# A change to a kernel

A Trainium2 kernel in raw Bass. Each change is traced through the code before it is run; then its result is given, and at the end why.

## The inputs

From the reference program:

~~~python
kernel_name = 'mk_adj_resnorm_d1_adj_r2_9a4d7a'
_drawn_inputs = setup_inputs
def setup_inputs(seed: int=0):
    np.random.seed(seed)
    _w = jnp.asarray
    def _rec_inputs():
        import jax
        import jax.numpy as jnp
        _gk = jax.random.key(seed)
        x = -0.0005207 + 1.001 * jax.random.normal(jax.random.fold_in(_gk, 1), (8, 1024, 64), jnp.float32)
        _a = jax.random.bernoulli(jax.random.fold_in(_gk, 2), 0.0078125, (1024, 1024))
        _a = jnp.logical_or(_a, jnp.swapaxes(_a, -1, -2))
        _a = jnp.logical_or(_a, jnp.eye(1024, dtype=bool))
        _af = _a.astype(jnp.float32)
        _af = _af * jax.random.uniform(jax.random.fold_in(_gk, 3), (1024, 1024), jnp.float32, 0.05, 1)
        adj = _af
        return (x, adj)
    x, adj = _rec_inputs()
    def _L0_gnn_setup():
        import jax, jax.numpy as jnp
        import numpy as np
        B, N, C_IN, C_OUT = (16, 1024, 64, 64)
        key = jax.random.key(seed)
        ks = jax.random.split(key, 7)
        scale = 1.0 / np.sqrt(C_IN)
        return {'x': jax.random.normal(ks[0], (B, N, C_IN), dtype=jnp.float32), 'adj': jax.random.uniform(ks[1], (N, N), dtype=jnp.float32), 'Wq': jax.random.normal(ks[2], (C_OUT, C_IN), dtype=jnp.float32) * scale, 'bq': jax.random.normal(ks[3], (C_OUT,), dtype=jnp.float32) * scale, 'Wk': jax.random.normal(ks[4], (C_OUT, C_IN), dtype=jnp.float32) * scale, 'bk': jax.random.normal(ks[5], (C_OUT,), dtype=jnp.float32) * scale, 'Wv': jax.random.normal(ks[6], (C_OUT, C_IN), dtype=jnp.float32) * scale}
    _L0_gnn_all = _L0_gnn_setup()
    _L0_gnn_in = {k: v for k, v in _L0_gnn_all.items() if k in ('Wq', 'bq', 'Wk', 'bk', 'Wv')}
    del _L0_gnn_all
    return {'x': x, 'adj': adj, 'L0_gnn_Wq': _L0_gnn_in['Wq'], 'L0_gnn_bq': _L0_gnn_in['bq'], 'L0_gnn_Wk': _L0_gnn_in['Wk'], 'L0_gnn_bk': _L0_gnn_in['bk'], 'L0_gnn_Wv': _L0_gnn_in['Wv']}
def setup_inputs(seed=0):
    import zlib
    import numpy as np
    out = dict(_drawn_inputs(seed))
    spreads = {}
    factors = {}
    for name, (base, spread) in spreads.items():
        noise = np.random.default_rng([zlib.crc32(name.encode()), seed]).standard_normal(out[name].shape)
        drawn = base * np.exp(spread * noise) if base else spread * noise
        out[name] = jnp.asarray(drawn.astype(out[name].dtype))
    for name, factor in factors.items():
        out[name] = (out[name] * factor).astype(out[name].dtype)
    return out
~~~

## The kernel

This version passes the check below.

~~~python
from contextlib import ExitStack
import concourse.bass as bass
from concourse import mybir
F32 = mybir.dt.float32
F32R = mybir.dt.float32r
ALU = mybir.AluOpType
ACT = mybir.ActivationFunctionType
AX_X = mybir.AxisListType.X
B, N, C = 8, 1024, 64
P = 128
NCH = N // P
BANK = 512
HALVES = N // BANK
STEPS = NCH // 2
EPS = 1e-5
SCORE_BUFS = 2
Y_BANKS = 2
RAW_ADJ = 2
ADJ_BUFS = 2
HEAD = 2
LOOPED = B - HEAD - 2
LAST = B - 1
HALF_K = NCH // HALVES
def bits(ap):
    return ap.bitcast(F32)
def gnn_resnorm_kernel(nc: bass.Bass, xT, xn, adjT, w_all, out):
    ctx = ExitStack()
    with ctx:
        def sb(name, shape, dt=F32):
            return ctx.enter_context(nc.sbuf_tensor(name, shape, dt))
        def pb(name, shape):
            return ctx.enter_context(nc.psum_tensor(name, shape, F32))
        def sem(name):
            return ctx.enter_context(nc.semaphore(name))
        weights = sb("weights", [P, 2 * P + 1])
        w_raw = weights[:, 0:P]
        wv = weights[:, P:2 * P]
        bias = weights[:, 2 * P:2 * P + 1]
        w_high = sb("w_high", [P, P], F32R)
        w_low = sb("w_low", [P, P], F32R)
        x_raw = sb("x_raw", [P, N])
        x_split = sb("x_split", [P, N], F32R)
        q_high = sb("q_high", [P, 2, N], F32R)
        q_low = sb("q_low", [P, 2, N], F32R)
        k_split = sb("k_split", [P, 2, N], F32R)
        x_nodes = sb("x_nodes", [P, NCH, B * C])
        xn_high = sb("xn_high", [P, NCH, B * C], F32R)
        xn_low = sb("xn_low", [P, NCH, B * C], F32R)
        adj_raw = sb("adj_raw", [P, RAW_ADJ, NCH * P])
        adj_high = sb("adj_high", [P, ADJ_BUFS, NCH * P], F32R)
        adj_low = sb("adj_low", [P, ADJ_BUFS, NCH * P], F32R)
        ax = sb("ax", [P, NCH, B * C])
        ax_scaled = sb("ax_scaled", [P, 2, NCH, C])
        probs = sb("probs", [P, 2, NCH, N])
        neg_max = sb("neg_max", [P, 2, NCH])
        sums = sb("sums", [P, 2, NCH])
        recip = sb("recip", [P, 2, NCH])
        agg = sb("agg", [P, N])
        y = sb("y", [P, NCH, C])
        cent = sb("cent", [P, NCH, C])
        normed = sb("normed", [P, NCH, C])
        stats = sb("stats", [P, NCH, 6])
        moments = sb("moments", [P, NCH, 2])
        var_eps = sb("var_eps", [P, NCH])
        rstd = sb("rstd", [P, NCH])
        neg_half = sb("neg_half", [P, NCH])
        start_mark = sb("start_mark", [P, 16])
        scores = [pb(f"scores{i}", [P, N]) for i in range(SCORE_BUFS)]
        acc = pb("acc", [P, N])
        misc = pb("misc", [P, N])
        xn_split = [sem(f"xn_split{i}") for i in range(4)]
        first_adj_split = sem("first_adj_split")
        last_divided = sem("last_divided")
        last_aggregated = [sem(f"last_aggregated{i}") for i in range(HALVES)]
        last_copied = [sem(f"last_copied{i}") for i in range(HALVES)]
        last_mixed = [sem(f"last_mixed{i}") for i in range(HALVES)]
        last_added = [sem(f"last_added{i}") for i in range(HALVES)]
        last_stats = [sem(f"last_stats{i}") for i in range(HALVES)]
        last_moments = [sem(f"last_moments{i}") for i in range(HALVES)]
        last_var = [sem(f"last_var{i}") for i in range(HALVES)]
        last_deviation = [sem(f"last_deviation{i}") for i in range(HALVES)]
        last_rstd = [sem(f"last_rstd{i}") for i in range(HALVES)]
        last_centered = [sem(f"last_centered{i}") for i in range(HALVES)]
        last_normalized = [sem(f"last_normalized{i}") for i in range(HALVES)]
        w_landed = sem("w_landed")
        x_landed = sem("x_landed")
        xn_landed = [sem(f"xn_landed{i}") for i in range(4)]
        adj_landed = [sem(f"adj_landed{i}") for i in range(RAW_ADJ)]
        q_doubled = [sem(f"q_doubled{i}") for i in range(2)]
        out_stored = sem("out_stored")
        projected = sem("projected")
        scores_ready = sem("scores_ready")
        ax_ready = sem("ax_ready")
        aggregated = sem("aggregated")
        mixed = sem("mixed")
        w_rounded = sem("w_rounded")
        x_rounded = sem("x_rounded")
        xn_rounded = [sem(f"xn_rounded{i}") for i in range(4)]
        adj_rounded = sem("adj_rounded")
        q_rounded = sem("q_rounded")
        k_rounded = sem("k_rounded")
        exp_done = sem("exp_done")
        agg_copied = sem("agg_copied")
        w_split = sem("w_split")
        q_split = sem("q_split")
        k_split_done = sem("k_split_done")
        max_done = sem("max_done")
        ax_copied = sem("ax_copied")
        recip_done = sem("recip_done")
        residual_added = sem("residual_added")
        stats_done = sem("stats_done")
        moments_done = sem("moments_done")
        var_done = sem("var_done")
        rstd_done = sem("rstd_done")
        constant_set = sem("constant_set")
        x_split_done = sem("x_split_done")
        adj_split = sem("adj_split")
        ax_divided = sem("ax_divided")
        centered = sem("centered")
        normalized = sem("normalized")
        XN_PARTS = len(xn_landed)
        XN_K = NCH // XN_PARTS
        FROM_ONE = (k_split_done, residual_added, agg_copied, scores_ready, mixed, centered,
                    aggregated, normalized, out_stored)
        def after(count):
            return count + 1
        def exp_count(batch, chunks):
            return batch * NCH + (chunks + SCORE_BUFS)
        def ax_count(group):
            return group + (1 + Y_BANKS)
        def half_k(h):
            return slice(h * HALF_K, (h + 1) * HALF_K)
        block = ctx.enter_context(nc.Block())
        @block.sync
        def _(sp):
            def load_x(batch):
                for half in range(2):
                    sp.dma_start(x_raw[half * C:(half + 1) * C, :], xT[batch]).then_inc(x_landed, 16)
            def load_adj(j):
                if j == RAW_ADJ:
                    sp.wait_ge(first_adj_split, 1)
                if j > RAW_ADJ:
                    sp.wait_ge(adj_split, j - RAW_ADJ)
                sp.dma_start(adj_raw[:, j % RAW_ADJ, :], adjT[j]).then_inc(adj_landed[j % RAW_ADJ], 16)
            load_x(0)
            load_adj(0)
            for part in range(XN_PARTS):
                ks = slice(part * XN_K, (part + 1) * XN_K)
                sp.dma_start(x_nodes[:, ks, :], xn[:, ks, :]).then_inc(xn_landed[part], 16)
            def double_q(batch, par):
                sp.wait_ge(q_rounded, batch * HALVES + HALVES)
                sp.dma_start(bits(q_high[C:P, par, :]), bits(q_high[0:C, par, :])).then_inc(q_doubled[par], 16)
                sp.wait_ge(q_split, batch * HALVES + HALVES)
                sp.dma_start(bits(q_low[C:P, par, :]), bits(q_low[0:C, par, :])).then_inc(q_doubled[par], 16)
            load_adj(1)
            double_q(0, 0)
            sp.wait_ge(x_split_done, 1)
            load_x(1)
            load_adj(2)
            sp.wait_ge(x_split_done, 2)
            load_x(2)
            double_q(1, 1)
            for j in range(3, 6):
                load_adj(j)
            sp.wait_ge(x_split_done, 3)
            load_x(3)
            load_adj(6)
            double_q(2, 0)
            load_adj(7)
            def store(b):
                sp.wait_ge(normalized, after(b + 1))
                sp.dma_start(out[b], normed[:, :, :]).then_inc(out_stored, 16)
            with sp.Fori(0, LOOPED // 2) as i:
                for par in range(2):
                    b = i * 2 + par
                    sp.wait_ge(x_split_done, b + HEAD + 2)
                    load_x(b + HEAD + 2)
                    double_q(b + HEAD + 1, 1 - par)
                    store(b)
            for b in range(LOOPED, LAST):
                if b + HEAD + 1 < B:
                    double_q(b + HEAD + 1, 1 - b % 2)
                store(b)
            for h in range(HALVES):
                sp.wait_ge(last_normalized[h], 1)
                sp.dma_start(out[LAST][:, h * HALF_K * C:(h + 1) * HALF_K * C],
                             normed[:, half_k(h), :]).then_inc(out_stored, 16)
            sp.wait_ge(out_stored, after(16 * (LAST + HALVES)))
        @block.tensor
        def _(pe):
            def project(batch):
                pe.wait_ge(x_split_done, batch + 1)
                pe.wait_ge(k_split_done, after(batch * HALVES))
                for h in range(HALVES):
                    cols = slice(h * BANK, (h + 1) * BANK)
                    nc.tensor.matmul(misc[:, cols], w_high[:, :], x_split[:, cols],
                                     start=True, stop=False)
                    nc.tensor.matmul(misc[:, cols], w_low[:, :], x_split[:, cols],
                                     start=False, stop=True).then_inc(projected, 1)
            def score(batch, par, u):
                if u == 0:
                    pe.wait_ge(q_doubled[par], (batch - par) * 16 + 32)
                    pe.wait_ge(k_split_done, after(batch * HALVES + HALVES))
                for s in range(2):
                    j = 2 * u + s
                    pe.wait_ge(exp_done, exp_count(batch, j + 1 - SCORE_BUFS))
                    for h in range(HALVES):
                        cols = slice(h * BANK, (h + 1) * BANK)
                        keys = k_split[:, par, j * P:(j + 1) * P]
                        nc.tensor.matmul(scores[s][:, cols], keys, q_high[:, par, cols],
                                         start=True, stop=False)
                        last = nc.tensor.matmul(scores[s][:, cols], keys, q_low[:, par, cols],
                                                start=False, stop=True)
                    last.then_inc(scores_ready, 1)
            def adj_times_x(group, u):
                if group == 0:
                    pe.wait_ge(first_adj_split, 1)
                else:
                    pe.wait_ge(adj_split, group)
                pe.wait_ge(ax_copied, group + 1)
                rows = acc[:, (u % Y_BANKS) * BANK:(u % Y_BANKS + 1) * BANK]
                a, b = adj_high[:, u % ADJ_BUFS, :], adj_low[:, u % ADJ_BUFS, :]
                for k in range(NCH):
                    if group == 0 and k % XN_K == 0:
                        pe.wait_ge(xn_split[k // XN_K], 1)
                    ms = slice(k * P, (k + 1) * P)
                    nc.tensor.matmul(rows, a[:, ms], xn_high[:, k, :], start=(k == 0), stop=False)
                    nc.tensor.matmul(rows, a[:, ms], xn_low[:, k, :], start=False, stop=False)
                    last = nc.tensor.matmul(rows, b[:, ms], xn_high[:, k, :], start=False,
                                            stop=(k == NCH - 1))
                last.then_inc(ax_ready, 1)
            def aggregate(b, par, u, into):
                if u == 0:
                    if into is acc:
                        pe.wait_ge(ax_divided, b + 1)
                    else:
                        pe.wait_ge(last_divided, 1)
                    pe.wait_ge(exp_done, exp_count(b, NCH))
                    if into is acc:
                        pe.wait_ge(agg_copied, after(b))
                for h in range(HALVES):
                    for s in range(2):
                        last = nc.tensor.matmul(
                            into[s * C:(s + 1) * C, h * BANK:(h + 1) * BANK],
                            ax_scaled[:, par, 2 * u + s, :],
                            probs[:, par, 2 * u + s, h * BANK:(h + 1) * BANK],
                            start=(u == 0), stop=(u == STEPS - 1))
                    if into is not acc and u == STEPS - 1:
                        last.then_inc(last_aggregated[h], 1)
                if into is acc:
                    last.then_inc(aggregated, 1)
            def mix(ks, done):
                for k in ks:
                    last = nc.tensor.matmul(misc[:, k * P:k * P + C], agg[:, k * P:(k + 1) * P],
                                            wv[:, 0:C], start=True, stop=True)
                last.then_inc(done, 1)
            pe.wait_ge(w_split, 1)
            project(0)
            for b in range(HEAD):
                for u in range(STEPS):
                    adj_times_x(b * STEPS + u, u)
                    if u == 0:
                        project(b + 1)
                    score(b, b, u)
            pe.wait_ge(ax_copied, ax_count(NCH - 1))
            def batch(b, par, scoring, projecting):
                for u in range(STEPS):
                    aggregate(b, par, u, acc)
                    if projecting and u == 0:
                        pe.wait_ge(residual_added, after(b))
                        project(b + HEAD + 1)
                    if scoring:
                        score(b + HEAD, par, u)
                if projecting:
                    pe.wait_ge(k_split_done, after((b + HEAD + 2) * HALVES))
                else:
                    pe.wait_ge(residual_added, after(b))
                pe.wait_ge(agg_copied, after(b + 1))
                mix(range(NCH), mixed)
            with pe.Fori(0, LOOPED // 2) as i:
                for par in range(2):
                    batch(i * 2 + par, par, True, True)
            for b in range(LOOPED, LAST - 1):
                batch(b, b % 2, b + HEAD < B, b + HEAD + 1 < B)
            for u in range(STEPS):
                aggregate(LAST - 1, (LAST - 1) % 2, u, acc)
            for u in range(STEPS):
                aggregate(LAST, LAST % 2, u, scores[0])
                if u == 1:
                    pe.wait_ge(residual_added, after(LAST - 1))
                    pe.wait_ge(agg_copied, after(LAST))
                    mix(range(NCH), mixed)
            pe.wait_ge(residual_added, after(LAST))
            for h in range(HALVES):
                pe.wait_ge(last_copied[h], 1)
                mix(range(h * HALF_K, (h + 1) * HALF_K), last_mixed[h])
        @block.scalar
        def _(act):
            act.dma_start(weights[:, :], w_all).then_inc(w_landed, 16)
            def round_x(batch):
                act.wait_ge(x_landed, batch * 32 + 32)
                if not isinstance(batch, int) or batch > 0:
                    act.wait_ge(projected, batch * HALVES)
                nc.scalar.activation(x_split[:, :], x_raw[:, :], ACT.Copy).then_inc(x_rounded, 1)
            def round_q(batch, par):
                for h in range(HALVES):
                    cols = slice(h * BANK, (h + 1) * BANK)
                    act.wait_ge(projected, batch * HALVES + (h + 1))
                    if not isinstance(batch, int) or batch > 1:
                        act.wait_ge(scores_ready, after((batch - 1) * NCH))
                    nc.scalar.activation(q_high[0:C, par, cols], misc[0:C, cols], ACT.Identity,
                                         bias=bias[0:C, :]).then_inc(q_rounded, 1)
            def round_k(batch, par):
                for h in range(HALVES):
                    cols = slice(h * BANK, (h + 1) * BANK)
                    act.wait_ge(projected, batch * HALVES + (h + 1))
                    nc.scalar.activation(k_split[C:P, par, cols], misc[C:P, cols], ACT.Identity,
                                         bias=bias[C:P, :]).then_inc(k_rounded, 1)
            def round_xn(part):
                act.wait_ge(xn_landed[part], 16)
                ks = slice(part * XN_K, (part + 1) * XN_K)
                nc.scalar.activation(xn_high[:, ks, :], x_nodes[:, ks, :], ACT.Copy).then_inc(xn_rounded[part], 1)
            def round_adj(group):
                act.wait_ge(adj_landed[group % RAW_ADJ], 16 * (group // RAW_ADJ + 1))
                act.wait_ge(ax_copied, group + 1)
                nc.scalar.activation(adj_high[:, group % ADJ_BUFS, :], adj_raw[:, group % RAW_ADJ, :],
                                     ACT.Copy).then_inc(adj_rounded, 1)
            def exps(batch, par, u, aggregating=None):
                if aggregating is not None:
                    act.wait_ge(aggregated, after(aggregating * STEPS + (u + 1)))
                for s in range(2):
                    j = 2 * u + s
                    act.wait_ge(max_done, batch * NCH + (j + 1))
                    nc.scalar.activation(probs[:, par, j, :], scores[s][:, :], ACT.Exp,
                                         bias=neg_max[:, par, j:j + 1],
                                         accum_out=sums[:, par, j:j + 1]).then_inc(exp_done, 1)
            act.wait_ge(w_landed, 16)
            nc.scalar.activation(w_high[:, :], w_raw, ACT.Copy).then_inc(w_rounded, 1)
            round_x(0)
            round_adj(0)
            round_xn(0)
            round_q(0, 0)
            round_xn(2)
            round_xn(3)
            round_k(0, 0)
            round_adj(1)
            round_x(1)
            for b in range(HEAD):
                for u in range(STEPS):
                    if b * STEPS + u + 2 < NCH:
                        round_adj(b * STEPS + u + 2)
                    if u == 0:
                        round_q(b + 1, (b + 1) % 2)
                    if u == 1:
                        round_k(b + 1, (b + 1) % 2)
                    if u == 2:
                        round_x(b + 2)
                    exps(b, b, u)
            def batch(b, par, scoring, projecting, splitting):
                for u in range(STEPS):
                    if u == STEPS - 1:
                        act.wait_ge(aggregated, after(b * STEPS + STEPS))
                        act.wait_ge(mixed, after(b))
                        nc.scalar.activation(agg[:, :], acc[:, :], ACT.Copy).then_inc(agg_copied, 1)
                    if projecting and u == 0:
                        round_q(b + HEAD + 1, 1 - par)
                    if projecting and u == 1:
                        round_k(b + HEAD + 1, 1 - par)
                    if splitting and u == 3:
                        round_x(b + HEAD + 2)
                    if scoring:
                        exps(b + HEAD, par, u, b)
            with act.Fori(0, LOOPED // 2) as i:
                for par in range(2):
                    batch(i * 2 + par, par, True, True, True)
            for b in range(LOOPED, LAST):
                batch(b, b % 2, b + HEAD < B, b + HEAD + 1 < B, b + HEAD + 2 < B)
            act.wait_ge(last_aggregated[0], 1)
            act.wait_ge(mixed, after(LAST))
            nc.scalar.activation(agg[:, 0:BANK], scores[0][:, 0:BANK], ACT.Copy).then_inc(last_copied[0], 1)
            for h in range(HALVES):
                act.wait_ge(last_var[h], 1)
                nc.scalar.activation(rstd[:, half_k(h)], var_eps[:, half_k(h)],
                                     ACT.Sqrt).then_inc(last_deviation[h], 1)
        @block.vector
        def _(dve):
            starts = [exp_done] * SCORE_BUFS + [ax_copied] * Y_BANKS + list(FROM_ONE)
            for n, semaphore in enumerate(starts):
                nc.vector.memset(start_mark[:, n:n + 1], 0.0).then_inc(semaphore, 1)
            def split_q(batch, par):
                for h in range(HALVES):
                    cols = slice(h * BANK, (h + 1) * BANK)
                    dve.wait_ge(q_rounded, batch * HALVES + (h + 1))
                    nc.vector.scalar_tensor_tensor(
                        out=q_low[0:C, par, cols], in0=misc[0:C, cols], scalar=bias[0:C, :],
                        in1=bits(q_high[0:C, par, cols]), op0=ALU.add, op1=ALU.subtract).then_inc(q_split, 1)
            def split_k(batch, par):
                for h in range(HALVES):
                    cols = slice(h * BANK, (h + 1) * BANK)
                    dve.wait_ge(k_rounded, batch * HALVES + (h + 1))
                    nc.vector.scalar_tensor_tensor(
                        out=k_split[0:C, par, cols], in0=misc[C:P, cols], scalar=bias[C:P, :],
                        in1=bits(k_split[C:P, par, cols]), op0=ALU.add, op1=ALU.subtract).then_inc(k_split_done, 1)
            def maxima(batch, par, u):
                for s in range(2):
                    j = 2 * u + s
                    dve.wait_ge(scores_ready, after(batch * NCH + (j + 1)))
                    nc.vector.tensor_reduce(neg_max[:, par, j:j + 1], scores[s][:, :], AX_X, ALU.max,
                                            negate=True).then_inc(max_done, 1)
            def reciprocals(batch, par):
                dve.wait_ge(exp_done, exp_count(batch, NCH))
                nc.vector.reciprocal(recip[:, par, :], sums[:, par, :]).then_inc(recip_done, 1)
            def residual_and_moments(b):
                dve.wait_ge(mixed, after(b + 1))
                dve.wait_ge(centered, after(b))
                nc.vector.tensor_tensor(y[:, :, :], misc[:, :].rearrange("p (k c) -> p k c", k=NCH)[:, :, 0:C],
                                        x_nodes[:, :, bass.ds(b * C, C)], ALU.add).then_inc(residual_added, 1)
                dve.wait_ge(residual_added, after(b + 1))
                for k in range(NCH):
                    last = nc.vector.bn_stats(stats[:, k, :], y[:, k, :])
                last.then_inc(stats_done, 1)
                dve.wait_ge(stats_done, b + 1)
                nc.vector.memset(start_mark[:, 0:1], 0.0)
                for k in range(NCH):
                    last = nc.vector.bn_aggr(moments[:, k, :], stats[:, k, :])
                last.then_inc(moments_done, 1)
                dve.wait_ge(moments_done, b + 1)
                dve.wait_ge(normalized, after(b))
                nc.vector.tensor_scalar(var_eps[:, :], moments[:, :, 1], EPS, None, ALU.add).then_inc(var_done, 1)
            def split_x(batch):
                dve.wait_ge(x_rounded, batch + 1)
                nc.vector.tensor_tensor(x_split[C:P, :], x_raw[C:P, :], bits(x_split[C:P, :]),
                                        ALU.subtract).then_inc(x_split_done, 1)
            def split_xn(part):
                ks = slice(part * XN_K, (part + 1) * XN_K)
                dve.wait_ge(xn_rounded[part], 1)
                nc.vector.tensor_tensor(xn_low[:, ks, :], x_nodes[:, ks, :], bits(xn_high[:, ks, :]),
                                        ALU.subtract).then_inc(xn_split[part], 1)
            dve.wait_ge(w_rounded, 1)
            nc.vector.tensor_tensor(w_low[:, :], w_raw, bits(w_high[:, :]), ALU.subtract).then_inc(w_split, 1)
            split_x(0)
            dve.wait_ge(adj_rounded, 1)
            nc.vector.tensor_tensor(adj_low[:, 0, :], adj_raw[:, 0, :], bits(adj_high[:, 0, :]),
                                    ALU.subtract).then_inc(first_adj_split, 1)
            dve.wait_ge(xn_landed[1], 16)
            ks = slice(XN_K, 2 * XN_K)
            nc.vector.tensor_copy(xn_high[:, ks, :], x_nodes[:, ks, :]).then_inc(xn_rounded[1], 1)
            split_xn(1)
            split_q(0, 0)
            split_xn(3)
            split_k(0, 0)
            split_x(1)
            for b in range(HEAD):
                for u in range(STEPS):
                    group = b * STEPS + u
                    dve.wait_ge(ax_ready, group + 1)
                    nc.vector.tensor_copy(ax[:, group, :],
                                          acc[:, (u % Y_BANKS) * BANK:(u % Y_BANKS + 1) * BANK]).then_inc(ax_copied, 1)
                    maxima(b, b, u)
                    if u == 0:
                        split_q(b + 1, (b + 1) % 2)
                    if u == 1:
                        split_k(b + 1, (b + 1) % 2)
                    if u == 2:
                        split_x(b + 2)
                        if b == 1:
                            reciprocals(0, 0)
            def batch(b, par, scoring, projecting, following):
                if following:
                    reciprocals(b + 1, 1 - par)
                if isinstance(b, int) and b + 1 == LAST:
                    dve.wait_ge(recip_done, LAST + 1)
                    dve.wait_ge(aggregated, after((LAST - 1) * STEPS))
                    nc.vector.tensor_tensor(ax_scaled[:, LAST % 2, :, :], ax[:, :, LAST * C:B * C],
                                            recip[:, LAST % 2, :].unsqueeze(2).broadcast_to([P, NCH, C]),
                                            ALU.mult).then_inc(last_divided, 1)
                for u in range(STEPS):
                    if scoring:
                        maxima(b + HEAD, par, u)
                    if projecting and u == 0:
                        split_q(b + HEAD + 1, 1 - par)
                    if projecting and u == 1:
                        split_k(b + HEAD + 1, 1 - par)
                residual_and_moments(b)
            with dve.Fori(0, LOOPED // 2) as i:
                for par in range(2):
                    batch(i * 2 + par, par, True, True, True)
            for b in range(LOOPED, LAST):
                batch(b, b % 2, b + HEAD < B, b + HEAD + 1 < B, b + 1 < B)
            dve.wait_ge(last_aggregated[1], 1)
            dve.wait_ge(mixed, after(LAST))
            nc.vector.tensor_copy(agg[:, BANK:N], scores[0][:, BANK:N]).then_inc(last_copied[1], 1)
            dve.wait_ge(centered, after(LAST))
            for h in range(HALVES):
                ks = half_k(h)
                dve.wait_ge(last_mixed[h], 1)
                nc.vector.tensor_tensor(y[:, ks, :], misc[:, :].rearrange("p (k c) -> p k c", k=NCH)[:, ks, 0:C],
                                        x_nodes[:, ks, LAST * C:B * C], ALU.add).then_inc(last_added[h], 1)
                dve.wait_ge(last_added[h], 1)
                for k in range(h * HALF_K, (h + 1) * HALF_K):
                    last = nc.vector.bn_stats(stats[:, k, :], y[:, k, :])
                last.then_inc(last_stats[h], 1)
                dve.wait_ge(last_stats[h], 1)
                for k in range(h * HALF_K, (h + 1) * HALF_K):
                    last = nc.vector.bn_aggr(moments[:, k, :], stats[:, k, :])
                last.then_inc(last_moments[h], 1)
                dve.wait_ge(last_moments[h], 1)
                dve.wait_ge(normalized, after(LAST))
                nc.vector.tensor_scalar(var_eps[:, ks], moments[:, ks, 1], EPS, None, ALU.add).then_inc(last_var[h], 1)
            dve.wait_ge(out_stored, after(16 * LAST))
            for h in range(HALVES):
                ks = half_k(h)
                dve.wait_ge(last_deviation[h], 1)
                nc.vector.reciprocal(recip[:, 0, ks], rstd[:, ks]).then_inc(last_rstd[h], 1)
                dve.wait_ge(last_rstd[h], 1)
                dve.wait_ge(last_centered[h], 1)
                nc.vector.tensor_tensor(normed[:, ks, :], cent[:, ks, :],
                                        recip[:, 0, ks].unsqueeze(2).broadcast_to([P, HALF_K, C]),
                                        ALU.mult).then_inc(last_normalized[h], 1)
        @block.gpsimd
        def _(pool):
            def split_x(batch):
                pool.wait_ge(x_rounded, batch + 1)
                nc.gpsimd.tensor_tensor(x_split[C:P, :], x_raw[C:P, :], bits(x_split[C:P, :]),
                                        ALU.subtract).then_inc(x_split_done, 1)
                pool.wait_ge(x_split_done, batch + 1)
            def divide_ax(b, par):
                pool.wait_ge(recip_done, b + 1)
                nc.gpsimd.tensor_tensor(ax_scaled[:, par, :, :], ax[:, :, bass.ds(b * C, C)],
                                        recip[:, par, :].unsqueeze(2).broadcast_to([P, NCH, C]),
                                        ALU.mult).then_inc(ax_divided, 1)
            def center(b):
                pool.wait_ge(moments_done, b + 1)
                pool.wait_ge(normalized, after(b))
                nc.gpsimd.tensor_tensor(cent[:, :, :], y[:, :, :],
                                        moments[:, :, 0:1].broadcast_to([P, NCH, C]),
                                        ALU.subtract).then_inc(centered, 1)
            def normalize(b):
                pool.wait_ge(var_done, b + 1)
                nc.gpsimd.tensor_tensor(rstd[:, :], var_eps[:, :], neg_half[:, :], ALU.pow).then_inc(rstd_done, 1)
                pool.wait_ge(rstd_done, b + 1)
                pool.wait_ge(centered, after(b + 1))
                pool.wait_ge(out_stored, after(b * 16))
                nc.gpsimd.tensor_tensor(normed[:, :, :], cent[:, :, :],
                                        rstd[:, :].unsqueeze(2).broadcast_to([P, NCH, C]),
                                        ALU.mult).then_inc(normalized, 1)
            nc.gpsimd.memset(neg_half[:, :], -0.5).then_inc(constant_set, 1)
            pool.wait_ge(constant_set, 1)
            for part in range(0, XN_PARTS, 2):
                pool.wait_ge(xn_rounded[part], 1)
                ks = slice(part * XN_K, (part + 1) * XN_K)
                nc.gpsimd.tensor_tensor(xn_low[:, ks, :], x_nodes[:, ks, :], bits(xn_high[:, ks, :]),
                                        ALU.subtract).then_inc(xn_split[part], 1)
            for j in range(1, NCH):
                pool.wait_ge(adj_rounded, j + 1)
                nc.gpsimd.tensor_tensor(adj_low[:, j % ADJ_BUFS, :], adj_raw[:, j % RAW_ADJ, :],
                                        bits(adj_high[:, j % ADJ_BUFS, :]), ALU.subtract).then_inc(adj_split, 1)
            pool.wait_ge(ax_copied, ax_count(NCH - 1))
            divide_ax(0, 0)
            def batch(b, par, splitting, following):
                if following:
                    pool.wait_ge(aggregated, after(b * STEPS))
                    divide_ax(b + 1, 1 - par)
                if splitting:
                    pool.wait_ge(ax_divided, b + 2)
                    split_x(b + HEAD + 2)
                center(b)
                normalize(b)
            with pool.Fori(0, LOOPED // 2) as i:
                for par in range(2):
                    batch(i * 2 + par, par, True, True)
            for b in range(LOOPED, LAST):
                batch(b, b % 2, b + HEAD + 2 < B, b + 1 < LAST)
            for h in range(HALVES):
                ks = half_k(h)
                pool.wait_ge(last_moments[h], 1)
                pool.wait_ge(normalized, after(LAST))
                nc.gpsimd.tensor_tensor(cent[:, ks, :], y[:, ks, :],
                                        moments[:, ks, 0:1].broadcast_to([P, HALF_K, C]),
                                        ALU.subtract).then_inc(last_centered[h], 1)
def kernel(x, adj, L0_gnn_Wq, L0_gnn_bq, L0_gnn_Wk, L0_gnn_bk, L0_gnn_Wv):
    import numpy as np
    import concourse.bacc as bacc
    from concourse.bass_utils import run_bass_kernel_spmd
    def laid(a):
        return np.ascontiguousarray(a)
    x, adj = np.asarray(x), np.asarray(adj)
    arrays = {
        "xT": laid(x.transpose(0, 2, 1)),
        "xn": laid(x.reshape(B, NCH, P, C).transpose(2, 1, 0, 3).reshape(P, NCH, B * C)),
        "adjT": laid(adj.reshape(NCH, P, NCH, P).transpose(0, 3, 2, 1).reshape(NCH, P, NCH * P)),
        "w_all": laid(np.hstack([
            np.tile(np.hstack([np.asarray(L0_gnn_Wq).T, np.asarray(L0_gnn_Wk).T]), (2, 1)),
            np.tile(np.asarray(L0_gnn_Wv).T, (2, 2)),
            np.hstack([np.asarray(L0_gnn_bq), np.asarray(L0_gnn_bk)]).reshape(P, 1)])),
    }
    nc = bacc.Bacc("TRN2", target_bir_lowering=False, num_devices=1)
    args = [nc.dram_tensor(name, a.shape, mybir.dt.from_np(a.dtype), kind="ExternalInput").ap()
            for name, a in arrays.items()]
    out = nc.dram_tensor("out", (B, P, NCH * C), F32, kind="ExternalOutput").ap()
    gnn_resnorm_kernel(nc, *args, out)
    r = run_bass_kernel_spmd(nc, [arrays], core_ids=[0])
    got = r.results[0]["out"]
    return laid(got.reshape(B, P, NCH, C).transpose(0, 2, 1, 3).reshape(B, N, C))
~~~

## The check

Each version is built for the chip and then run in the instruction-level simulator with its race detector on. The run must end, and the outputs must be finite and agree with the reference within bounds. A version can fail by a data race, a semaphore race, a deadlock, NaN or inf, wrong values, a read of memory that it has not written, or a refusal by the build. The simulator fills memory that was never written with NaN and refuses most reads of bytes that still belong to an earlier tile.

## Change 1, to the kernel above

~~~diff
--- before.py
+++ after.py
@@ -41,8 +41,9 @@
         x_raw = sb("x_raw", [P, N])
         x_split = sb("x_split", [P, N], F32R)
         q_high = sb("q_high", [P, 2, N], F32R)
-        q_low = sb("q_low", [P, 2, N], F32R)
+        q_low = sb("q_low", [P, 2, BANK], F32R)
         k_split = sb("k_split", [P, 2, N], F32R)
+        k_high = sb("k_high", [C, 2, N], F32R)
         x_nodes = sb("x_nodes", [P, NCH, B * C])
         xn_high = sb("xn_high", [P, NCH, B * C], F32R)
         xn_low = sb("xn_low", [P, NCH, B * C], F32R)
@@ -86,7 +87,7 @@
         x_landed = sem("x_landed")
         xn_landed = [sem(f"xn_landed{i}") for i in range(4)]
         adj_landed = [sem(f"adj_landed{i}") for i in range(RAW_ADJ)]
-        q_doubled = [sem(f"q_doubled{i}") for i in range(2)]
+        high_doubled = [sem(f"high_doubled{i}") for i in range(2)]
         out_stored = sem("out_stored")
         projected = sem("projected")
         scores_ready = sem("scores_ready")
@@ -102,7 +103,6 @@
         exp_done = sem("exp_done")
         agg_copied = sem("agg_copied")
         w_split = sem("w_split")
-        q_split = sem("q_split")
         k_split_done = sem("k_split_done")
         max_done = sem("max_done")
         ax_copied = sem("ax_copied")
@@ -149,23 +149,27 @@
                 sp.dma_start(x_nodes[:, ks, :], xn[:, ks, :]).then_inc(xn_landed[part], 16)
             def double_q(batch, par):
                 sp.wait_ge(q_rounded, batch * HALVES + HALVES)
-                sp.dma_start(bits(q_high[C:P, par, :]), bits(q_high[0:C, par, :])).then_inc(q_doubled[par], 16)
-                sp.wait_ge(q_split, batch * HALVES + HALVES)
-                sp.dma_start(bits(q_low[C:P, par, :]), bits(q_low[0:C, par, :])).then_inc(q_doubled[par], 16)
+                sp.dma_start(bits(q_high[C:P, par, :]), bits(q_high[0:C, par, :])).then_inc(high_doubled[par], 16)
+            def double_k(batch, par):
+                sp.wait_ge(k_rounded, batch * HALVES + HALVES)
+                sp.dma_start(bits(k_high[:, par, :]), bits(k_split[C:P, par, :])).then_inc(high_doubled[par], 16)
             load_adj(1)
             double_q(0, 0)
             sp.wait_ge(x_split_done, 1)
             load_x(1)
+            double_k(0, 0)
             load_adj(2)
             sp.wait_ge(x_split_done, 2)
             load_x(2)
             double_q(1, 1)
+            double_k(1, 1)
             for j in range(3, 6):
                 load_adj(j)
             sp.wait_ge(x_split_done, 3)
             load_x(3)
             load_adj(6)
             double_q(2, 0)
+            double_k(2, 0)
             load_adj(7)
             def store(b):
                 sp.wait_ge(normalized, after(b + 1))
@@ -176,10 +180,12 @@
                     sp.wait_ge(x_split_done, b + HEAD + 2)
                     load_x(b + HEAD + 2)
                     double_q(b + HEAD + 1, 1 - par)
+                    double_k(b + HEAD + 1, 1 - par)
                     store(b)
             for b in range(LOOPED, LAST):
                 if b + HEAD + 1 < B:
                     double_q(b + HEAD + 1, 1 - b % 2)
+                    double_k(b + HEAD + 1, 1 - b % 2)
                 store(b)
             for h in range(HALVES):
                 sp.wait_ge(last_normalized[h], 1)
@@ -199,18 +205,20 @@
                                      start=False, stop=True).then_inc(projected, 1)
             def score(batch, par, u):
                 if u == 0:
-                    pe.wait_ge(q_doubled[par], (batch - par) * 16 + 32)
+                    pe.wait_ge(high_doubled[par], (batch - par) * 16 + 32)
                     pe.wait_ge(k_split_done, after(batch * HALVES + HALVES))
                 for s in range(2):
                     j = 2 * u + s
                     pe.wait_ge(exp_done, exp_count(batch, j + 1 - SCORE_BUFS))
+                    keys = slice(j * P, (j + 1) * P)
                     for h in range(HALVES):
                         cols = slice(h * BANK, (h + 1) * BANK)
-                        keys = k_split[:, par, j * P:(j + 1) * P]
-                        nc.tensor.matmul(scores[s][:, cols], keys, q_high[:, par, cols],
+                        nc.tensor.matmul(scores[s][:, cols], k_split[:, par, keys], q_high[:, par, cols],
                                          start=True, stop=False)
-                        last = nc.tensor.matmul(scores[s][:, cols], keys, q_low[:, par, cols],
-                                                start=False, stop=True)
+                    nc.tensor.matmul(scores[s][:, 0:BANK], k_high[:, par, keys], q_low[0:C, par, :],
+                                     start=False, stop=True)
+                    last = nc.tensor.matmul(scores[s][:, BANK:N], k_split[C:P, par, keys], q_low[C:P, par, :],
+                                            start=False, stop=True)
                     last.then_inc(scores_ready, 1)
             def adj_times_x(group, u):
                 if group == 0:
@@ -392,8 +400,8 @@
                     cols = slice(h * BANK, (h + 1) * BANK)
                     dve.wait_ge(q_rounded, batch * HALVES + (h + 1))
                     nc.vector.scalar_tensor_tensor(
-                        out=q_low[0:C, par, cols], in0=misc[0:C, cols], scalar=bias[0:C, :],
-                        in1=bits(q_high[0:C, par, cols]), op0=ALU.add, op1=ALU.subtract).then_inc(q_split, 1)
+                        out=q_low[h * C:(h + 1) * C, par, :], in0=misc[0:C, cols], scalar=bias[0:C, :],
+                        in1=bits(q_high[0:C, par, cols]), op0=ALU.add, op1=ALU.subtract)
             def split_k(batch, par):
                 for h in range(HALVES):
                     cols = slice(h * BANK, (h + 1) * BANK)
~~~

### Trace

1. Hunks in order.
 - `q_low` becomes [P, 2, BANK]; new `k_high` [C, 2, N].
 - `q_doubled` is renamed `high_doubled`; semaphore `q_split` is removed.
 - Sync queue: `double_q` keeps only the `q_high` copy. New `double_k` waits `k_rounded` and copies `k_split[C:P]` into `k_high`. Calls for batches 0, 1, 2 sit in the prologue, with others in the loop and the tail.
 - `score`: two K=128 matmuls, then one K=64 matmul per bank, on partitions 0-63 and 64-127.
 - `split_q`: half h writes partitions h*64 to h*64+63 of `q_low`; its increment is gone.

2. Space, in bytes per partition.
 - weights with w_high and w_low: 1028 + 1024 = 2052.
 - x_raw and x_split 8192, giving 10244.
 - q_high 8192, q_low 4096, k_split 8192, k_high 8192, giving 38916.
 - x_nodes, xn_high, xn_low 49152, giving 88068.
 - three adj buffers 24576, giving 112644.
 - ax 16384 and ax_scaled 4096, giving 133124.
 - probs 65536, giving 198660.
 - neg_max, sums, recip 192, and agg 4096, giving 202948.
 - y, cent, normed 6144, giving 209092; small ones 416, giving 209508.

 The Trainium skill's SBUF page puts the usable size at about 208 KiB, or 212992. About 3.4 KiB remains, so the growth of 4096 fits.

3. Arithmetic of `score`. `k_split` holds the low part on 0-63 and the high part on 64-127, and `q_high` is on both halves, so the K=128 matmul gives (k_low + k_high)·q_high. Half 0 adds `k_high[:, par, keys]` with `q_low[0:C]`, both on partitions 0-63. Half 1 adds `k_split[C:P]` with `q_low[C:P]`, both on 64-127. The only product left out is k_low·q_low, which is second order. Each half is its own 2 KiB bank, so the second `start=True` clears nothing of the first, and the two row tiles write different banks. Start partitions 0 and 64 are legal tile rows.

4. Does the engine allow `split_q` to write `q_low[64:128]` from inputs on 0-63? `split_k` shifts 64 to 0 with the same instruction. Both inputs start at partition 0, only one is in PSUM, and the output is in SBUF. No obstacle is seen.

5. With `q_split` gone, who orders the read of `q_low`? `score` waits `k_split_done, after(batch * HALVES + HALVES)`, which `split_k` raises later on the same vector queue. That queue is strict FIFO, and the increments fire on completion. Rewriting for batch b waits `q_rounded`; `round_q` waited `scores_ready` at `after((batch - 1) * NCH)`, which covers every score of batch b-2. That closes the reuse.

6. `k_high` reuse follows the same chain: `double_k(b)` waits for `k_rounded` of b, which the scalar queue raises only after that `scores_ready` wait. `high_doubled[par]` gets two DMAs of 16 per batch. `score` waits 32 for batches 0 and 1, and 64 for 2 and 3. Totals agree, and the next pair cannot start before the earlier wait has passed.

7. The new wait on the sync queue needs a run by hand. Could `double_k` hold back a load that the scalar queue needs before it reaches `round_k`? First trip: the sync queue issues load_x(0), load_adj(0), the xn parts and load_adj(1), then double_q(0,0), load_x(1) and double_k(0,0), which needs `k_rounded` 2. The scalar queue runs round_x(0), round_adj(0), round_xn(0), round_q(0), round_xn(2), round_xn(3), round_k(0). All these loads were issued earlier, and project(0) needs only `w_split`, `x_split_done` 1 and `k_split_done` 1 (the start mark). The wait for 2 is met.

8. Next, sync issues load_adj(2), which needs `first_adj_split`. It then waits `x_split_done` 2, which needs round_x(1). That sits behind round_adj(1), whose load was issued and whose `ax_copied` wait of 2 is met by the start marks. Sync issues load_x(2). `double_q(1, 1)` needs `q_rounded` 4, from round_q(1) at b=0, u=0. Ahead of it is round_adj(2), needing `adj_landed[0]` 32 (loads 0 and 2, both issued) and `ax_copied` 3, which follows group 0's matmuls. project(1) runs after group 0. So `q_rounded` reaches 4 and the DMA is issued.

9. Now `double_k(1, 1)`: `sp.wait_ge(k_rounded, batch * HALVES + HALVES)` is a wait for 4. round_k(0) supplied 2. The rest comes from round_k(1), at `if u == 1` in the scalar loop with b=0. In that same trip the first statement is `round_adj(b * STEPS + u + 2)`, which is round_adj(3). It waits `adj_landed[group % RAW_ADJ], 16 * (group // RAW_ADJ + 1)`, that is `adj_landed[1]` at 16·(1+1) = 32.

10. Who raises `adj_landed[1]` to 32? load_adj(1) gave 16. The next odd load is load_adj(3), in `for j in range(3, 6): load_adj(j)`, which the sync queue issues directly after `double_k(1, 1)`. No other engine issues adj loads. Sync therefore waits for round_k(1), the scalar queue waits in round_adj(3) ahead of round_k(1), and its data is a load behind the waiting sync instruction. The cycle is closed.

11. Could the scalar queue skip ahead, or does the trip reach u=1 at all? At u=0, exps(0,0,0) needs `max_done` 2 from score(0,0,0). That needs `high_doubled[0]` 32, both DMAs of which were issued in step 7, and `k_split_done` 3. So it completes and the scalar queue arrives at round_adj(3). The queue is in order, so round_k(1) cannot pass. Before the change the sync queue waited here only for `q_rounded` and `q_split`, both produced in trip u=0, so load_adj(3) was reachable.

12. Remaining places: `double_k(2, 0)` stands before load_adj(7) and after load_adj(6), while round_k(2) is at b=1, u=1 behind round_adj(7). This has the same shape, but execution never gets there. In the main loop no adj load is involved.

13. Weighing: the space, the operands, the accumulation groups and the buffer reuse hold. The cycle of steps 9 and 10 depends on program order alone, so it is certain on every schedule, early in batch 0. No race was found in the instructions that run before it. The forecast is a deadlock, with sync waiting for `k_rounded` 4 and the scalar queue for `adj_landed[1]` 32.

Verdict before the run: it deadlocks (chance of passing: 3 in 100).

### Result

The version deadlocked.

~~~text
DeadlockException: Deadlock detected!
simulate(): machine quiescent with 38 timeline(s) still parked — deadlock:
  core 0 I-1328: parked on SemWait { wait: SyncWait { sync_type: semaphore, id: 152, ant_name: Some("k_rounded"), wait_mode: sem_ge_imm, wait_value: Some(3), wait_reg: None }, receive_overhead_ns: 7 }
  core 0 I-1748: parked on SemWait { wait: SyncWait { sync_type: semaphore, id: 150, ant_name: Some("adj_rounded"), wait_mode: sem_ge_imm, wait_value: Some(4), wait_reg: None }, receive_overhead_ns: 35 }
[cut]
~~~

## Trying a fix

Steps 9 and 10 found it. Vector's `split_k(1, 1)` awaits `k_rounded` 3; pool's j = 3 split awaits `adj_rounded` 4; both starve behind scalar's `round_adj(3)`. `double_k(1, 1)` must follow load_adj(3). Step 12's twin before load_adj(7) also moves.

~~~diff
--- before.py
+++ after.py
@@ -163,13 +163,13 @@
             load_x(2)
             double_q(1, 1)
-            double_k(1, 1)
             for j in range(3, 6):
                 load_adj(j)
+            double_k(1, 1)
             sp.wait_ge(x_split_done, 3)
             load_x(3)
             load_adj(6)
             double_q(2, 0)
+            load_adj(7)
             double_k(2, 0)
-            load_adj(7)
             def store(b):
                 sp.wait_ge(normalized, after(b + 1))
~~~

`load_adj(5)` needs only `adj_split` 3, whose chain stops at round_adj(3), so `round_k(1)` becomes reachable and its copy is issued before `score(1, 1, 0)`. load_adj(7) now precedes the wait for `k_rounded` 6. Counts, space and reuse stay as traced. The remaining risk is a later fault hidden by the deadlock, chiefly in the row tiles or the shifted `q_low` write; it looks small. Chance of passing: 90 in 100.

The patched version passed the check.

The patched version passes, so both moves together close the deadlock; neither was run alone, and nothing was run on a chip. The patch cures the fault and keeps the whole change. Of the first move, load 3 alone had to go first; the copy of `double_k(1, 1)` now also queues behind loads 4 and 5, whose waits reach no further than `adj_split` 3.

## Why change 1 failed

Each queue runs its waits in program order, as the code has it, so a load behind a wait cannot help to satisfy that wait. Before the change, the prologue's `q_rounded` and `q_split` waits needed no load still queued behind them. The two printed waits belong to the vector and pool queues, which starve behind the cycle; the waits of the sync and scalar queues that form it are not in the printed lines and are read from the code. A chip would hang too (not run), since the Trainium skill's page on debugging hangs lists unsatisfiable semaphore waits as a cause.

The trace in hindsight. The forecast of a deadlock was right, and by the real cause; steps 9 and 10 decided it. Recounted and confirmed: 209508 bytes against about 208 KiB, `high_doubled` at 32 then 64, `ax_copied` 3 for `round_adj(2)`. Step 12 named a second cycle at `double_k(2, 0)`; the patched version does not have it, because `load_adj(7)` now comes first. The patched version keeps the K=64 matmuls, the partition shift in `split_q` and the removal of `q_split`, so the doubts of steps 3 to 6 are settled for the check only.

To carry over. When a change adds a wait to a queue that also issues loads, find the instruction that satisfies it and list every wait ahead of that instruction on its own queue. Any load of the first queue that those waits need, directly or through the waits of further queues, must be issued before the new wait.
